# A change to a kernel

A Trainium2 kernel in raw Bass. Each change is traced through the code before it is run; then its result is given, and at the end why.

## The inputs

The reference program's inputs, by name, type and shape:

~~~text
x: float32 [2, 512, 512]
ctx_512: float32 [2, 1024, 128]
g_xattn: float32 [1]
g_ffn: float32 [1]
L0_xattn_Wq: float32 [2048, 512]
L0_xattn_w_kc_q: float32 [16, 128, 384]
L0_xattn_w_kc_kv: float32 [16, 128, 128]
L0_xattn_W_qr: float32 [16, 384, 64]
L0_xattn_W_kr: float32 [16, 128, 64]
L0_xattn_Wo: float32 [512, 2048]
L0_ffn_w1: float32 [2048, 512]
L0_ffn_g1: float32 [512]
L0_ffn_w2: float32 [2048, 512]
L0_ffn_g2: float32 [512]
L0_ffn_w3: float32 [512, 2048]
L0_ffn_g3: float32 [2048]
~~~

## The kernel

This version passes the check below. Parts that the changes do not touch are left out, as marked.

~~~python
from contextlib import ExitStack
import numpy as np
import concourse.bass as bass
from concourse import mybir
ALU = mybir.AluOpType
ACT = mybir.ActivationFunctionType
F32 = mybir.dt.float32
F32R = mybir.dt.float32r
BF16 = mybir.dt.bfloat16
FP8 = mybir.dt.float8e4
I32 = mybir.dt.int32
I16 = mybir.dt.int16
AX_X = mybir.AxisListType.X
P = 128
BATCH, SEQ, DIM = 2, 512, 512
LCTX, DC = 1024, 128
HEADS, HK, DCQ, R = 16, 128, 384, 64
FF = 2048
TOK = BATCH * SEQ
TT = TOK // P
ST = SEQ // P
LT = LCTX // P
DT = DIM // P
# ... lines 24 to 27 left out
WPARTS = 4
WHALF = FF // 2
# ... lines 30 to 34 left out
SCORE_STEP = {3: (1, 1), 7: (2, 0)}
# ... lines 36 to 47 left out
    {0: ("m",), 2: ("a",), 4: ("out", 3, 0), 5: ("out", 3, 1), 6: ("b", 0)},
    {0: ("b", 1), 2: ("q", 0), 4: ("out", 0, 0), 5: ("out", 0, 1)},
    {0: ("k", 0, 0), 1: ("k", 0, 1), 4: ("out", 1, 0), 5: ("out", 1, 1)},
    {0: ("k", 1, 0), 1: ("q", 1), 2: ("k", 1, 1), 4: ("out", 2, 0), 5: ("out", 2, 1)},
# ... lines 52 to 57 stand in the diff
        behind = task[0] in ("m", "a", "k", "q")
        return not (first and before or last and behind)
    early = last and w == 3
    return {c - early: task for c, task in SIDE[w].items() if wanted(task)}
PROLOGUE_TASKS = [("m",), ("a",), ("k", 0, 0), ("k", 0, 1), ("q", 0, 0), ("q", 0, 1), ("q", 1), ("k", 1, 0), ("k", 1, 1)]
CTX_BANK = 3
PRO_BANK = (0, 1, CTX_BANK, 0, 2, 0, CTX_BANK, 0, CTX_BANK)
PRO_INDEX = {t: i for i, t in enumerate(PROLOGUE_TASKS)}
WARM_PRODUCTS = 11
LN1_GROUPS = (slice(0, 2), slice(2, 4), slice(4, 8))
def orders(first, last):
    seq = [t for w in range(4) for _, t in sorted(side_tasks(w, first, last).items())]
    skip = 2 if first else 0
    return {t: i + skip for i, t in enumerate(seq)}
def task_before(variant, w, c):
    if c == 0 and w == 0:
        return None
    return side_tasks(w if c else w - 1, variant == "first", variant == "last").get((c - 1) % LT)
ORDER = {"first": orders(True, False), "mid": orders(False, False), "last": orders(False, True)}
# ... lines 77 to 86 stand in the diff
    return HI_PER_PAIR * p + (HI_BASE + HI_ORDER[variant][task])
BANKS = 3
PLACES = 51
def bank_users(first, last):
    users = []
    for w in range(4):
        side = side_tasks(w, first, last)
# ... lines 94 to 98 left out
USERS = {v: bank_users(v == "first", v == "last") for v in ("first", "mid", "last")}
PLACE0 = {"first": PLACES - 1 - len(USERS["first"]), "mid": 0, "last": 0}
PLACE = {v: {u: PLACE0[v] + i for i, u in enumerate(us)} for v, us in USERS.items()}
assert len(USERS["mid"]) <= PLACES and USERS["first"][-3:] == USERS["mid"][-3:]
def bank_of(variant, user):
    return PLACE[variant][user] % BANKS
def bank_before(variant, user):
    at = PLACE[variant][user] - BANKS
    if at < PLACE0[variant]:
        if variant == "first":
            return None, False
        at += PLACES
        mid = USERS["mid"]
        return (mid[at], True) if at < len(mid) else (None, False)
    return USERS[variant][at - PLACE0[variant]], False
def build(nc, A):
    with ExitStack() as ctx:
        def sb(name, shape, dt=F32):
            return ctx.enter_context(nc.sbuf_tensor(name, shape, dt))
        def pst(name, shape, dt=F32):
            return ctx.enter_context(nc.psum_tensor(name, shape, dt))
        def sem(name):
            return ctx.enter_context(nc.semaphore(name))
# ... lines 122 to 127 stand in the diff
        silu_warm = small[:, 24:25]
        w_mean = small[:, 48:51]
        w_eps = small[:, 51:54]
        W_INV = 54
# ... lines 132 to 144 left out
        f_scr = small[:, 190:208]
        ln2_rstd = small[:, 208:216]
        ln2_nbias = small[:, 216:224]
# ... lines 148 to 157 stand in the diff
        k_lo = sa("k_lo", [P, BATCH, LCTX], F32R)
        q_hi = sa("q_hi", [P, BATCH, SEQ], F32R)
        q_lo = sa("q_lo", [P, BATCH, SEQ], F32R)
        wq_s = sa("wq_s", [P, 2, DIM])
# ... lines 162 to 169 stand in the diff
        wkr_s = sa("wkr_s", [P, 2, R])
        kv_hi = sa("kv_hi", [P, BATCH, LT, DC], F32R)
        kv_lo = sa("kv_lo", [P, BATCH, LT, DC], F32R)
        et_hi = sa("et_hi", [P, ET_RING, NF], F32R)
        et_lo = sa("et_lo", [P, ET_RING, NF], F32R)
        ctx_hi = sa("ctx_hi", [P, 2, SEQ], F32R)
        ctx_lo = sa("ctx_lo", [P, 2, SEQ], F32R)
        b_hi = sa("b_hi", [P, 2, DIM], F32R)
        b_lo = sa("b_lo", [P, 2, DIM], F32R)
        wkv_s = sa("wkv_s", [P, 2, DC])
        wo_s = sa("wo_s", [P, 2, DIM])
# ... lines 181 to 184 left out
        q12T = sb("q12T", [P, 2, 2, DT, P], BF16)
# ... lines 186 to 189 left out
        h_f = sb("h_f", [P, 2, FF])
        hg = sb("hg", [P, 2, FF])
        junk_h = sb("junk_h", [P, FF])
        qn3 = sb("qn3", [P, 2, FF], I16)
        q3T = sb("q3T", [P, 2, FF // P, P], BF16)
# ... lines 195 to 213 left out
        XT_BANK = (ps_s4[:, 0, :], ps_s4[:, 1, :], ps_b[:, 1, :], ps_b[:, 2, :], ps_ctx[:, :], ps_b[:, 1, :], ps_b[:, 2, :], ps_b[:, 0, :])
        KVT_BANK = (ps_s4[:, 2, :], ps_s4[:, 3, :], ps_b[:, 1, :], ps_b[:, 2, :])
        xn = E[:, 1, :, :].rearrange("p a b -> p (a b)").rearrange("p (t d) -> p t d", d=DIM)
# ... lines 217 to 222 stand in the diff
        ld_const, ld_gate = sem("ld_const"), sem("ld_gate")
        ld_qw, ld_kr, ld_bw, ld_g, ld_g3 = (sem(n) for n in ("ld_qw", "ld_kr", "ld_bw", "ld_g", "ld_g3"))
        ld_w = [sem("ld_w0"), sem("ld_w1")]
        dve_pro, pow_done, xnt_psum, xnt_copied = (sem(n) for n in ("dve_pro", "pow_done", "xnt_psum", "xnt_copied"))
        xn_dve, xn_pool = sem("xn_dve"), sem("xn_pool")
        kv0_front, kv0_back, kv1_ready = (sem(n) for n in ("kv0_front", "kv0_back", "kv1_ready"))
# ... lines 229 to 234 stand in the diff
        scores_done, max_done, exp_done, inv_done, scaled = (
            sem(n) for n in ("scores_done", "max_done", "exp_done", "inv_done", "scaled"))
        et_done, ethi_done, et_split, pv_done, ctxhi_done, ctx_done = (
            sem(n) for n in ("et_done", "ethi_done", "et_split", "pv_done", "ctxhi_done", "ctx_done"))
        pool_passed, pe_passed, dve_passed, act_passed = (sem(n) for n in ("pool_passed", "pe_passed", "dve_passed", "act_passed"))
        w_taken, w_total, mean_chain, w_tanh_ready = (
            sem(n) for n in ("w_taken", "w_total", "mean_chain", "w_tanh_ready"))
        x_dram = A["x"].rearrange("(t p) d -> p t d", p=P)
        out_dram = A["out"].rearrange("(t p) d -> p t d", p=P)
        ctx_dram = A["ctx"].rearrange("(b p l) d -> p b l d", p=P, b=BATCH)
        trig_dram = A["trig"].rearrange("c (p l) d -> p c l d", p=P)
        block = ctx.enter_context(nc.Block())
        LAST_SIDE = SIDE_PER_PAIR * 7 + SIDE_BASE + len(ORDER["last"])
        def rope_parts(eng, b, ls):
            half = DC // 2
            def pairs(x, lo, hi):
                return x[:, b, ls, lo:hi].rearrange("p l (i two) -> p l i two", two=2)
            def table(c, lo, hi):
                n = (hi - lo) // 2
                return trig[:, c, ls, lo // 2:hi // 2].rearrange("p l (i o) -> p l i o", o=1)\
                    .broadcast_to([P, ls.stop - ls.start, n, 2])
            return (lambda: eng.tensor_tensor(pairs(rot, 0, half), pairs(kv_raw, half, DC), table(1, 0, half), ALU.mult),
                    lambda: eng.tensor_tensor(pairs(rot, half, DC), pairs(kv_raw, 0, half), table(1, half, DC), ALU.mult),
                    lambda: eng.tensor_tensor(pairs(kv_raw, 0, DC), pairs(kv_raw, 0, DC), table(0, 0, DC), ALU.mult),
                    lambda: eng.tensor_tensor(kv_raw[:, b, ls, :], kv_raw[:, b, ls, :], rot[:, b, ls, :], ALU.add))
        FRONT, BACK, WHOLE = slice(0, LT // 2), slice(LT // 2, LT), slice(0, LT)
        def is0(p):
            return isinstance(p, int) and p == 0
# ... lines 263 to 266 left out
        y_ready, yg_ready, yam_ready, yms_ready, yrms_ready, yfac_chain, q12_ready, ydeq_ready = (
            sem(n) for n in ("y_ready", "yg_ready", "yam_ready", "yms_ready", "yrms_ready",
                             "yfac_chain", "q12_ready", "ydeq_ready"))
        t12_done, q12T_ready, gate_done, up_done, sil_done, h_done, hg_done, ham_ready = (
            sem(n) for n in ("t12_done", "q12T_ready", "gate_done", "up_done", "sil_done", "h_done", "hg_done",
                             "ham_ready"))
        hms_ready, hms_scaled, hrms_ready, hfac_chain, q3_ready, t3_done, et_free = (
            sem(n) for n in ("hms_ready", "hms_scaled", "hrms_ready", "hfac_chain", "q3_ready",
                             "t3_done", "et_free"))
        hdeq_ready, q3_half, hsq_done = sem("hdeq_ready"), sem("q3_half"), sem("hsq_done")
        mm3_done, side_read, stored, ffn_chain, atanh_dve, atanh_act, ln2_var, ln2_done, ln2_bias = (
            sem(n) for n in ("mm3_done", "side_read", "stored", "ffn_chain", "atanh_dve", "atanh_act", "ln2_var",
# ... lines 279 to 310 left out
        def ffn_sp(sp):
# ... lines 312 to 316 left out
            with sp.Fori(0, TT) as t:
                sp.wait_ge(side_read, t + (SIDE_READ0 + 1))
                sp.dma_start(out_dram[:, bass.ds(t, 1), :], x_sb[:, bass.ds(t, 1), :]).then_inc(stored, 16)
# ... lines 320 to 340 left out
        def hidden_root(pool, t, k):
# ... lines 342 to 344 left out
            nc.gpsimd.tensor_scalar(ms, ms, 1.0 / FF, RMS_EPS, ALU.mult, ALU.add).then_inc(hms_scaled, 1)
# ... lines 346 to 400 left out
        def ffn_pe_early(pe, w, c):
            if (w, c) in TURN_AT:
                if TURN_AT[w, c][0] < 0:
                    pe.wait_ge(exp_done, ST * UNITS)
# ... lines 405 to 472 left out
        def norm_act(act, t, k):
# ... lines 474 to 476 left out
            nc.scalar.activation(y_f[:, k, :], x_tile(t + 2), ACT.Identity, bias=small[:, bass.ds(t + 218, 1)],
                                 scale=small[:, bass.ds(t + 210, 1)]).then_inc(y_ready, 1)
# ... lines 479 to 484 left out
        def turned_rows(act, t, k):
            act.wait_ge(t12_done, t + 2)
            copy_act(q12T[:, 1 - k, :, :, :].rearrange("p i c s -> p (i c s)"), t12_bank(t).bitcast(I16)).then_inc(q12T_ready, 1)
        def hidden_square(act, t, k):
# ... lines 489 to 491 left out
            nc.scalar.activation(junk_h[:, :], h_f[:, k, :], ACT.Square, accum_out=h_ms[:, k:k + 1]).then_inc(hms_ready, 1)
# ... lines 493 to 503 left out
        def ffn_act(act):
            t3 = ps_et.rearrange("p a b -> p (a b)").bitcast(I16).rearrange("p (a c) -> p a c", a=2)
            def step(t, k, mm=False, norm=False, turn=False, quant=False, out=False):
                if norm and t > 2:
                    norm_act(act, t, k)
                for c in range(HC):
# ... lines 510 to 515 left out
                    if out and c in T3_AT:
                        a = T3_AT.index(c)
                        act.wait_ge(t3_done, 2 * t + (a - 3))
                        copy_act(q3T[:, k, 8 * a:8 * a + 8, :].rearrange("p c s -> p (c s)"), t3[:, a, :]).then_inc(et_free, 1)
# ... lines 520 to 536 left out
            def square_part(c):
# ... lines 538 to 540 left out
                nc.scalar.activation(junk_h[:, c * NF:(c + 1) * NF], h_f[:, LAST % 2, c * NF:(c + 1) * NF], ACT.Square,
                                     accum_out=h_sq4[:, c:c + 1]).then_inc(hsq_done, 1)
# ... lines 543 to 548 left out
            def copy_half(t, a):
                act.wait_ge(t3_done, 2 * t + (a + 1))
                copy_act(q3T[:, t % 2, 8 * a:8 * a + 8, :].rearrange("p c s -> p (c s)"), t3[:, a, :]).then_inc(et_free, 1)
# ... lines 552 to 565 left out
        def ln2_stats(dve, i):
            tiles = range(TT)[LN2_GROUPS[i]]
            if i < 3:
                dve.wait_ge(side_freed, side_index(7, "last", ("out", i, 1)) + 1)
# ... lines 570 to 651 left out
        def dve_last_outs(dve):
            for s in range(2):
                dve.wait_ge(side_done, LAST_SIDE + s + 1)
                x = x_sb[:, 6 + s, :]
                nc.vector.scalar_tensor_tensor(x, ps_b[:, s % 3, :], g_tanh[:, 0:1], x, ALU.mult, ALU.add)\
                    .then_inc(side_freed if s == 0 else side_read, 1)
# ... lines 658 to 691 left out
        def ffn_dve(dve):
# ... lines 693 to 709 left out
            def step(t, k, mm=False, norm=False, turn=False, quant=False, out=False):
# ... lines 711 to 760 left out
                if out and not (isinstance(t, int) and t == LAST):
# ... lines 762 to 778 left out
        def halves_before(p, mode):
            return SUM_HALVES * p if mode == "sum" else QUANT_HALVES * p + (SUM_HALVES - QUANT_HALVES) * SUM_PAIRS
        def load_q(sp, p):
            sp.dma_start(wkcq_s[:, :, :, :], A["wkcqT"][bass.ds(p, 1)].rearrange("o q h t k -> q (o h) t k")).then_inc(ld_qw, 16)
            sp.dma_start(wqr_s[:, :, :, :], A["wqr"][bass.ds(p, 1)].rearrange("o q h t r -> q (o h) t r")).then_inc(ld_qw, 16)
        def load_wq(sp, p):
            sp.dma_start(wq_s[:, :, :], A["wq"][bass.ds(p, 1)].rearrange("o h k d -> k (o h) d")).then_inc(ld_wq, 16)
        def load_kr(sp, p):
            sp.dma_start(wkr_s[:, :, :], A["wkr"][bass.ds(p, 1)].rearrange("o h d r -> d (o h) r")).then_inc(ld_kr, 16)
        def load_bw(sp, p):
            sp.dma_start(wkv_s[:, :, :], A["wkv"][bass.ds(p, 1)].rearrange("o h k d -> k (o h) d")).then_inc(ld_bw, 16)
            sp.dma_start(wo_s[:, :, :], A["woT"][bass.ds(p, 1)].rearrange("o h k d -> k (o h) d")).then_inc(ld_bw, 16)
        def sp_pair(sp, p, variant, mode):
            if is0(p):
                load_bw(sp, p)
            if variant != "last":
                sp.wait_ge(side_done, 2 if is0(p) else SIDE_PER_PAIR * p + (SIDE_BASE - SIDE_PER_PAIR + ORDER["mid"][("a",)] + 1))
                load_q(sp, p + 1)
# ... lines 797 to 799 left out
            if not is0(p):
                sp.wait_ge(side_done, SIDE_PER_PAIR * p + (SIDE_BASE - SIDE_PER_PAIR + ORDER["mid"][("b", 1)] + 1))
                load_bw(sp, p)
            if mode is None:
                return
            if is0(p):
                for ready in (kv0_front, kv0_back, kv1_ready):
                    sp.wait_ge(ready, 1)
            for g in range(SUM_HALVES if mode == "sum" else QUANT_HALVES):
                if not (is0(p) and g < 2):
                    sp.wait_ge(w_taken, halves_before(p, mode) + (g - 1))
                j, half = divmod(g, 2)
                row = p + WPARTS * j if mode == "sum" else WPARTS * p + (j - WPARTS * SUM_PAIRS)
                sp.dma_start(w_stage[:, half, :], A["wffn"][bass.ds(row, 1), :, half * WHALF:(half + 1) * WHALF]
                             .rearrange("o p f -> p (o f)")).then_inc(ld_w[half], 16)
        @block.sync
# ... lines 816 to 828 stand in the diff
            for p in range(4, 7):
                sp_pair(sp, p, "mid", "quant")
            sp_pair(sp, 7, "last", None)
            ffn_sp(sp)
        def pool_scale(pool, p, w, t):
            e = E[:, w % 2, t, :]
            k = (w % 2) * ST + t
            pool.wait_ge(inv_done, 16 * p + (4 * w + t + 1))
            pool.sem_inc(pool_passed, 1)
            nc.gpsimd.tensor_scalar(e, e, rowinv[:, k:k + 1], 1.0, ALU.mult, ALU.mult).then_inc(scaled, 1)
        def pool_unit(pool, p, w, last=False):
            for t in range(ST):
# ... lines 841 to 851 stand in the diff
            pool.dma_start(g_raw[:, 1:2], A["g_f"].partition_broadcast(P)).then_inc(ld_gate, 16)
            def root(i):
                cols = LN1_GROUPS[i]
                pool.wait_ge(ln_var, i + 1)
                nc.gpsimd.tensor_tensor(ln_rstd[:, cols], ln_eps[:, cols], minus_half[:, cols], ALU.pow).then_inc(pow_done, 1)
            def normed_row(t):
# ... lines 858 to 864 stand in the diff
            turn_a()
            turn_b().then_inc(rope_pool, 1)
            pool.wait_ge(rope_pool, 1)
# ... lines 868 to 880 stand in the diff
            normed_row(6)
            normed_row(7)
            pool.wait_ge(rope_pool, 4)
            add().then_inc(kv1_ready, 1)
# ... lines 885 to 891 stand in the diff
        def out_matmuls(into, u, s):
            for h in range(2):
                cols = slice((2 * s + h) * P, (2 * s + h + 1) * P)
                nc.tensor.matmul(into, ctx_hi[:, u % 2, cols], b_hi[:, h, :], start=(h == 0), stop=False)
                nc.tensor.matmul(into, ctx_lo[:, u % 2, cols], b_hi[:, h, :], start=False, stop=False)
                last = nc.tensor.matmul(into, ctx_hi[:, u % 2, cols], b_lo[:, h, :], start=False, stop=(h == 1))
            return last
        def query_rows(task):
            return slice(0, SEQ) if len(task) == 2 else slice(task[2] * SEQ // 2, (task[2] + 1) * SEQ // 2)
        def prologue_bank(i):
            return ps_ctx[:, :] if PRO_BANK[i] == CTX_BANK else ps_b[:, PRO_BANK[i], :]
        def side_matmuls(pe, p, variant, task, into, at=None):
            kind = task[0]
            q = p if at is not None else p + 1
            if kind == "m":
                pe.wait_ge(ld_qw, 32 * q + 32)
                if at is not None:
                    pe.wait_ge(mz_zeroed, 1)
                for h in range(2):
                    for t in range(QT):
                        rhs = wqr_s[:, h, t, :].rearrange("p (o r) -> p o r", o=1).broadcast_to([P, 2, R])
                        last = nc.tensor.matmul(into[:, h * P:(h + 1) * P].rearrange("p (o r) -> p o r", o=2),
                                                wkcq_s[:, h, t, :], rhs, start=(t == 0), stop=(t == QT - 1))
            elif kind == "a":
                pe.wait_ge(side_freed, 1 if at is not None else side_index(p, variant, ("m",)) + 1)
                pe.wait_ge(ld_wq, 16 * q + 16)
                for c in range(DT):
                    for h in range(2):
                        last = nc.tensor.matmul(into[:, c * P:(c + 1) * P], wq_s[:, h, c * P:(c + 1) * P],
                                                mz[:, h, :], start=(h == 0), stop=(h == 1))
            elif kind == "k":
                _, b, j = task
                pe.wait_ge(wk_ready, 1 if at is not None else p + 2)
                if at is not None:
                    pe.wait_ge(kvt_ready, 2 * b + j + 1)
                cols = slice(j * NF, (j + 1) * NF)
                wh = wk_hi[:, :, :].rearrange("p a r -> p (a r)")
                wl = wk_lo[:, :, :].rearrange("p a r -> p (a r)")
                nc.tensor.matmul(into, wh, kvT_hi[:, b, cols], start=True, stop=False)
                nc.tensor.matmul(into, wl, kvT_hi[:, b, cols], start=False, stop=False)
                last = nc.tensor.matmul(into, wh, kvT_lo[:, b, cols], start=False, stop=True)
            elif kind == "q":
                b, rows = task[1], query_rows(task)
# ... lines 935 to 945 stand in the diff
                last = nc.tensor.matmul(into, wkv_s[:, h, :], wo_s[:, h, :], start=True, stop=True)
            else:
                _, u, s = task
                if u == 0 and s == 0:
                    pe.wait_ge(side_freed, side_index(p, variant, ("b", 1)) + 1)
                pe.wait_ge(ctx_done, 4 * p if u == 3 else 4 * p + u + 1)
                last = out_matmuls(into, u, s)
            last.then_inc(side_done, 1)
        def score_matmuls(pe, p, w, s):
            if not (is0(p) and w == 0 and s == 0):
                pe.wait_ge(exp_done, 16 * p + (4 * w + 2 * s))
            b, half = divmod(w, 2)
            rows = slice((2 * half + s) * P, (2 * half + s + 1) * P)
            for j in range(2):
                cols = slice(j * NF, (j + 1) * NF)
                for i, (q, k) in enumerate(((q_hi, k_hi), (q_hi, k_lo), (q_lo, k_hi))):
                    for h in range(HEADS_AT_ONCE):
                        head = slice(h * R, (h + 1) * R)
                        last = nc.tensor.matmul(ps_s[:, h, cols], q[head, b, rows], k[head, b, cols],
# ... lines 965 to 967 left out
        def pv_matmuls(pe, p, w, c):
            pe.wait_ge(et_split, 32 * p + (8 * w + c + 1))
            if c == 0 and not (is0(p) and w == 0):
# ... lines 971 to 976 left out
        def wait_bank(pe, p, variant, user):
            before, earlier = bank_before(variant, user)
            if before is None:
                if variant == "first" and bank_of(variant, user) == 0:
                    pe.wait_ge(side_freed, PRO_INDEX["k", 1, 0] + 1)
            elif before[0] == "turn":
                pe.wait_ge(et_split, 32 * p + (8 * before[1] + before[2] + 1 - (32 if earlier else 0)))
            elif earlier:
                pe.wait_ge(side_freed, side_index(p, "mid", before) + (1 - SIDE_PER_PAIR))
            else:
                pe.wait_ge(side_freed, side_index(p, variant, before) + 1)
        mean_psum = ps_b[:, (PLACES - 1) % BANKS, 0:24]
        def mean_matmul(pe):
# ... lines 990 to 992 left out
            pe.wait_ge(side_freed, side_index(3, "mid", before) + 1)
            nc.tensor.matmul(mean_psum, minus_half[:, 0:1].broadcast_to([P, P]), w_sum, start=True, stop=True).then_inc(w_total, 1)
        def pe_pair(pe, p, variant, mean=False):
            for w in range(4):
                tasks = side_tasks(w, variant == "first", variant == "last")
                for c in range(LT):
                    if c == 0:
                        pe.wait_ge(scaled, 16 * p + (4 * w + 4))
                    if is0(p) and w == 0 and c == 1:
                        pe.wait_ge(side_freed, len(PROLOGUE_TASKS))
# ... lines 1003 to 1005 left out
                    into = ps_b[:, bank_of(variant, ("turn", w, c)), :]
# ... lines 1007 to 1010 left out
                    ahead, half = SCORE_STEP.get(c, (4, 0))
                    if w + ahead < (4 if variant == "last" else 6) and ahead < 4:
                        if (w + ahead, half) == (2, 0) and not is0(p):
                            pe.wait_ge(side_freed, side_index(p, "mid", max(BATCH1, key=ORDER["mid"].get)) + (1 - SIDE_PER_PAIR))
                        elif (w + ahead, half) == (4, 0):
                            pe.wait_ge(side_freed, side_index(p, variant, max(BATCH0, key=ORDER[variant].get)) + 1)
# ... lines 1017 to 1025 left out
        def pe_last_out(pe, s):
            if s == 0:
                pe.wait_ge(et_split, LT * UNITS)
                pe.wait_ge(ctx_done, UNITS)
                pe.wait_ge(side_freed, LAST_SIDE)
            out_matmuls(ps_b[:, s % 3, :], 3, s).then_inc(side_done, 1)
        @block.tensor
        def _(pe):
            def task(i):
                side_matmuls(pe, 0, "first", PROLOGUE_TASKS[i], prologue_bank(i), at=i)
            def turn_kv(g, into):
                b, half = divmod(g, 2)
                pe.wait_ge(kv1_ready if b else (kv0_front, kv0_back)[half], 1)
                for l in range(4):
                    last = nc.tensor.transpose(into[:, l * P:(l + 1) * P], kv_raw[:, b, 4 * half + l, :], ident[:, :])
                last.then_inc(kvt_psum, 1)
            def turn_x(t, into):
                ready, count = {0: (xn_dve, 1), 1: (xn_dve, 2), 2: (xn_pool, 1), 3: (xn_pool, 2),
                                4: (xn_dve, 3), 5: (xn_dve, 4), 6: (xn_pool, 3), 7: (xn_pool, 4)}[t]
                pe.wait_ge(ready, count)
                for c in range(DT):
                    last = nc.tensor.transpose(into[:, c * P:(c + 1) * P], xn[:, t, c * P:(c + 1) * P], ident[:, :])
                last.then_inc(xnt_psum, 1)
            pe.wait_ge(mz_zeroed, 1)
            for _ in range(WARM_PRODUCTS):
# ... lines 1051 to 1061 stand in the diff
            turn_x(2, XT_BANK[2])
            pe.wait_ge(side_freed, 5)
            score_matmuls(pe, 0, 0, 0)
            turn_x(3, XT_BANK[3])
            task(5)
            turn_x(4, XT_BANK[4])
            score_matmuls(pe, 0, 0, 1)
            pe.wait_ge(xnt_copied, 4)
            turn_x(5, XT_BANK[5])
            turn_x(6, XT_BANK[6])
            pe.wait_ge(side_freed, 6)
            turn_x(7, XT_BANK[7])
            pe.wait_ge(xnt_copied, 6)
            turn_kv(2, KVT_BANK[2])
            pe.wait_ge(xnt_copied, 7)
# ... lines 1077 to 1080 left out
            pe.wait_ge(side_freed, 7)
            task(8)
            pe_pair(pe, 0, "first")
            with pe.Fori(1, 4) as p:
                pe_pair(pe, p, "mid")
            mean_matmul(pe)
            for p in range(4, 7):
                pe_pair(pe, p, "mid", mean=True)
# ... lines 1089 to 1092 left out
        def copy_act(out, in_):
            return nc.scalar.activation(out, in_, ACT.Copy)
        def side_high(act, p, variant, task, bank_in, at=None):
            idx = side_index(p, variant, task) if at is None else at
            act.wait_ge(side_done, idx + 1)
            kind = task[0]
            if kind == "k":
                _, b, j = task
                cols = slice(j * NF, (j + 1) * NF)
                last = copy_act(k_hi[:, b, cols], bank_in)
# ... lines 1103 to 1111 stand in the diff
                act.wait_ge(kv0_back, 1)
            else:
                act.wait_ge(kv1_ready, 1)
            copy_act(kv_hi[:, b, :, :], kv_raw[:, b, :, :]).then_inc(kvhi_ready, 1)
        def wk_high(act, ready):
            act.wait_ge(ld_kr, ready)
            copy_act(wk_hi[:, :, :], wkr_s[:, :, :]).then_inc(wkhi_ready, 1)
        def exp_tile(act, p, w, t):
            act.wait_ge(max_done, 16 * p + (4 * w + t + 1))
            k = (w % 2) * ST + t
            nc.scalar.activation(E[:, w % 2, t, :], ps_s[:, t % 2, :], ACT.Exp, bias=negmax[:, k:k + 1],
                                 accum_out=rowsum[:, k:k + 1]).then_inc(exp_done, 1)
        def ctx_high(act, p, w):
            act.wait_ge(pv_done, 32 * p + (8 * w + 8))
            copy_act(ctx_hi[:, w % 2, :], ps_ctx[:, :]).then_inc(ctxhi_done, 1)
        def sum_half(act, p, g):
            j, half = divmod(g, 2)
            if not (is0(p) and g == 0):
# ... lines 1130 to 1136 stand in the diff
            if g == 0:
                act.wait_ge(mean_chain, 4)
            act.wait_ge(ld_w[half], 8 * halves_before(p, "quant") + 16 * (j + 1))
            act.sem_inc(act_passed, 1)
            nc.scalar.activation(w_stage[:, half, :], w_stage[:, half, :], ACT.Tanh, scale=small[:, bass.ds(p + (W_INV - SUM_PAIRS), 1)])\
                .then_inc(w_tanh_ready, 1)
        def act_pair(act, p, variant, mode):
            g = 0
            for w in range(4):
                for c in range(LT):
                    if c == CTX_STEP and w:
                        ctx_high(act, p, w - 1)
                    elif c == CTX_STEP and variant != "first":
                        ctx_high(act, p - 1, 3)
                    task = task_before(variant, w, c)
                    if task and task[0] in HI_KINDS:
                        side_high(act, p, variant, task, ps_b[:, bank_of(variant, task), :])
                    act.wait_ge(et_done, 32 * p + (8 * w + c + 1))
                    copy_act(et_hi[:, c % ET_RING, :], ps_b[:, bank_of(variant, ("turn", w, c)), :]).then_inc(ethi_done, 1)
                    if c in EXP_STEP and not (variant == "last" and w == 3):
                        exp_tile(act, *next_unit(p, w), EXP_STEP[c])
                    if (w, c) == WK_AT and variant != "last":
# ... lines 1159 to 1164 stand in the diff
                    if c in TANH_STEPS[w] and mode == "quant":
                        tanh_half(act, p, g)
                        g += 1
                    if variant == "last":
# ... lines 1169 to 1176 stand in the diff
            def task(i):
                side_high(act, 0, "first", PROLOGUE_TASKS[i], prologue_bank(i), at=i)
            def kvt_high(g):
                b, half = divmod(g, 2)
                act.wait_ge(kvt_psum, g + 1)
# ... lines 1182 to 1193 stand in the diff
            xnt_copy(3)
            exp_tile(act, 0, 0, 0)
            exp_tile(act, 0, 0, 1)
# ... lines 1197 to 1201 left out
            kvt_high(2)
            kvt_high(3)
# ... lines 1204 to 1209 left out
            act_pair(act, 0, "first", "sum")
            with act.Fori(1, 4) as p:
                act_pair(act, p, "mid", "sum")
            for p in range(4, 7):
                act_pair(act, p, "mid", "quant")
            act_pair(act, 7, "last", None)
            silu(act, 0, 0, 3)
            ctx_high(act, 7, 3)
            ffn_act(act)
        def lo_part(out, full, hi):
# ... lines 1220 to 1234 stand in the diff
                last = lo_part(k_lo[:, b, cols], bank_in, k_hi[:, b, cols])
            elif kind == "q":
                rows = query_rows(task)
                last = lo_part(q_lo[:, task[1], rows], bank_in[:, 0:rows.stop - rows.start], q_hi[:, task[1], rows])
            elif kind == "b":
                last = lo_part(b_lo[:, task[1], :], bank_in, b_hi[:, task[1], :])
            else:
# ... lines 1242 to 1247 stand in the diff
        def wk_low(dve, ready):
            dve.wait_ge(wkhi_ready, ready)
            lo_part(wk_lo[:, :, :], wkr_s[:, :, :], wk_hi[:, :, :]).then_inc(wk_ready, 1)
        def max_tile(dve, p, w, t):
            dve.wait_ge(scores_done, 16 * p + (4 * w + t + 1))
            k = (w % 2) * ST + t
            nc.vector.tensor_reduce(negmax[:, k:k + 1], ps_s[:, t % 2, :], AX_X, ALU.max, negate=True).then_inc(max_done, 1)
        def inv_tile(dve, p, w, t):
            dve.wait_ge(exp_done, 16 * p + (4 * w + t + 1))
            k = (w % 2) * ST + t
            nc.vector.reciprocal(rowinv[:, k:k + 1], rowsum[:, k:k + 1]).then_inc(inv_done, 1)
        def ctx_low(dve, p, w):
            dve.wait_ge(ctxhi_done, 4 * p + (w + 1))
            lo_part(ctx_lo[:, w % 2, :], ps_ctx[:, :], ctx_hi[:, w % 2, :]).then_inc(ctx_done, 1)
        def round_half(dve, p, g):
            j, half = divmod(g, 2)
# ... lines 1264 to 1269 stand in the diff
        def dve_pair(dve, p, variant, mode):
            g = 0
            for w in range(4):
                scores = not (variant == "last" and w == 3)
                for c in range(LT):
# ... lines 1275 to 1277 left out
                    elif c == CTX_STEP and variant != "first":
# ... lines 1279 to 1285 left out
                    lo_part(et_lo[:, c % ET_RING, :], ps_b[:, bank_of(variant, ("turn", w, c)), :], et_hi[:, c % ET_RING, :])\
# ... lines 1287 to 1292 left out
                    if c in MAX_STEP and scores:
                        max_tile(dve, *next_unit(p, w), MAX_STEP[c])
                    if (w, c) == WK_AT and variant != "last":
# ... lines 1296 to 1301 stand in the diff
                    if variant == "last":
                        ffn_dve_early(dve, w, c)
        @block.vector
        def _(dve):
# ... lines 1306 to 1312 left out
            def stats(i):
                cols = LN1_GROUPS[i]
                for t in range(TT)[cols]:
                    if t % 2 == 0:
                        dve.wait_ge(ld_x[t // 2], 16)
                    last = nc.vector.bn_stats(ln_st[:, t, :], x_sb[:, t, :])
                link(last)
                for t in range(TT)[cols]:
                    last = nc.vector.bn_aggr(ln_mv[:, t, :], ln_st[:, t, :])
                link(last)
                nc.vector.tensor_scalar(ln_eps[:, cols], ln_mv[:, cols, 1], LN_EPS, None, ALU.add).then_inc(ln_var, 1)
            def negbias(i):
                cols = LN1_GROUPS[i]
                dve.wait_ge(pow_done, i + 1)
                nc.vector.scalar_tensor_tensor(ln_nbias[:, cols], ln_mv[:, cols, 0], -1.0, ln_rstd[:, cols], ALU.mult, ALU.mult)\
                    .then_inc(ln_bias, 1)
            def normed_row(t):
                nc.vector.tensor_scalar(xn[:, t, :], x_sb[:, t, :], ln_mv[:, t, 0:1], ln_rstd[:, t:t + 1],
                                        ALU.subtract, ALU.mult).then_inc(xn_dve, 1)
            def task(i):
                side_low(dve, 0, "first", PROLOGUE_TASKS[i], prologue_bank(i), at=i, hi_at=i - 2)
            def kvt_low(g):
                b, hf = divmod(g, 2)
# ... lines 1336 to 1345 stand in the diff
            turn_a()
            link(turn_b())
# ... lines 1348 to 1360 stand in the diff
            max_tile(dve, 0, 0, 0)
            max_tile(dve, 0, 0, 1)
            negbias(2)
            normed_row(4)
            inv_tile(dve, 0, 0, 0)
            normed_row(5)
# ... lines 1367 to 1379 left out
            dve_pair(dve, 0, "first", "sum")
            with dve.Fori(1, 4) as p:
                dve_pair(dve, p, "mid", "sum")
# ... lines 1383 to 1385 left out
            nc.vector.tensor_scalar(w_mean, w_mean, -2.0 / (DIM * FF), None, ALU.mult).then_inc(mean_chain, 1)
# ... lines 1387 to 1429 left out
~~~

## The check

Each version is built for the chip and then run in the instruction-level simulator with its race detector on. The run must end, and the outputs must be finite and agree with the reference within bounds. A version can fail by a data race, a semaphore race, a deadlock, NaN or inf, wrong values, a read of memory that it has not written, or a refusal by the build. The simulator fills memory that was never written with NaN and refuses most reads of bytes that still belong to an earlier tile.

## Change 1, to the kernel above

~~~diff
--- before.py
+++ after.py
@@ -52,6 +52,8 @@
 ]
 WK_AT = (1, 1)
 KV1_AT = (1, 6)
+XN_AT = ((0, 2), (0, 6), (1, 3), (1, 7))
+XN_LOAD_PAIR = 5
 def side_tasks(w, first, last):
     def wanted(task):
         before = task[:2] == ("out", 3)
@@ -77,10 +79,10 @@
 BATCH0, BATCH1 = ([("q", b), ("k", b, 0), ("k", b, 1)] for b in range(BATCH))
 SIDE_PER_PAIR = len(ORDER["mid"])
 SIDE_BASE = len(PROLOGUE_TASKS) - 2
-HI_KINDS = ("q", "k", "b")
+HI_KINDS = ("a", "q", "k", "b")
 HI_ORDER = {v: {t: i for i, t in enumerate([t for t in o if t[0] in HI_KINDS])} for v, o in ORDER.items()}
 HI_PER_PAIR = len(HI_ORDER["mid"])
-HI_BASE = sum(t[0] in HI_KINDS for t in PROLOGUE_TASKS)
+HI_BASE = sum(t[0] in HI_KINDS and t[0] != "a" for t in PROLOGUE_TASKS)
 def side_index(p, variant, task):
     return SIDE_PER_PAIR * p + (SIDE_BASE + ORDER[variant][task])
 def hi_index(p, variant, task):
@@ -122,6 +124,12 @@
         ident = sb("ident", [P, P])
         x_sb = sb("x_sb", [P, TT, DIM])
         small = sb("small", [P, 256])
+        with ExitStack() as place:
+            place.enter_context(nc.sbuf_tensor("first_matrix", [P, WPARTS, FF], FP8))
+            xnT1 = place.enter_context(nc.sbuf_tensor("xnT1", [P, 2, DT, SEQ], F32R))
+        with ExitStack() as place:
+            place.enter_context(nc.sbuf_tensor("first_matrices", [P, 2 * WPARTS, FF], FP8))
+            xnT1_full = place.enter_context(nc.sbuf_tensor("xnT1_full", [P, DT, SEQ], F32))
         wq8 = sb("wq8", [P, 3 * WPARTS, FF], FP8)
         E = sb("E", [P, 2, ST, LCTX])
         w_sum = small[:, 0:24]
@@ -148,10 +156,13 @@
         ln2_eps = small[:, 224:232]
         ln_nbias = small[:, 248:256]
         ln2_mv = small[:, 232:248].rearrange("p (t c) -> p t c", c=2)
+        with ExitStack() as place:
+            place.enter_context(nc.sbuf_tensor("xnT_high_place", [P, DT, SEQ], F32))
+            xnT0_full = place.enter_context(nc.sbuf_tensor("xnT0_full", [P, DT, SEQ], F32))
         att = ExitStack()
         def sa(name, shape, dt=F32):
             return att.enter_context(nc.sbuf_tensor(name, shape, dt))
-        xnT = sa("xnT", [P, DT, TOK])
+        xnT = sa("xnT", [P, 2, DT, SEQ], F32R)
         kvT_hi = sa("kvT_hi", [P, BATCH, LCTX], F32R)
         kvT_lo = sa("kvT_lo", [P, BATCH, LCTX], F32R)
         k_hi = sa("k_hi", [P, BATCH, LCTX], F32R)
@@ -162,8 +173,10 @@
         wkcq_s = sa("wkcq_s", [P, 2, QT, HK])
         wqr_s = sa("wqr_s", [P, 2, QT, R])
         w_stage = sa("w_stage", [P, 2, WHALF])
-        w_neg = sa("w_neg", [P, WHALF], BF16)
-        a_sb = sa("a_sb", [P, DT, P])
+        with ExitStack() as place:
+            a_full = place.enter_context(nc.sbuf_tensor("a_full", [P, DT, P], F32))
+        a_hi = sa("a_hi", [P, DT, P], F32R)
+        a_lo = sa("a_lo", [P, DT, P], F32R)
         mz = sa("mz", [P, 2, P])
         wk_hi = sa("wk_hi", [P, 2, R], F32R)
         wk_lo = sa("wk_lo", [P, 2, R], F32R)
@@ -217,6 +230,8 @@
         early = wq8[:, :, :].rearrange("p a b -> p (a b)").bitcast(F32)
         kv_raw = early[:, 0:BATCH * LCTX].rearrange("p (b l d) -> p b l d", b=BATCH, d=DC)
         rot = early[:, BATCH * LCTX:2 * BATCH * LCTX].rearrange("p (b l d) -> p b l d", b=BATCH, d=DC)
+        XNT, XNT_FULL = (xnT, xnT1), (xnT0_full, xnT1_full)
+        xn_dram = nc.dram_tensor("xn_split", (BATCH, P, 2 * DT * SEQ), F32R, kind="Internal").ap()
         trig = w_stage[:, 0, 0:LT * DC].rearrange("p (c l d) -> p c l d", c=2, d=DC // 2)
         ld_x = [sem("ld_x" + str(i)) for i in range(TT // 2)]
         ld_ctx, ld_trig, ld_wq = [sem("ld_ctx0"), sem("ld_ctx1")], sem("ld_trig"), sem("ld_wq")
@@ -229,6 +244,7 @@
         ln_var, ln_bias, rope_pool, kvlo_ready = (sem(n) for n in ("ln_var", "ln_bias", "rope_pool", "kvlo_ready"))
         kvhi_ready, kvt_psum, kvthi_ready, kvt_ready = (
             sem(n) for n in ("kvhi_ready", "kvt_psum", "kvthi_ready", "kvt_ready"))
+        xn_high, xn_split, xn_kept, ld_xn = (sem(n) for n in ("xn_high", "xn_split", "xn_kept", "ld_xn"))
         gate_ready, mz_zeroed = sem("gate_ready"), sem("mz_zeroed")
         side_done, side_hi, side_freed = sem("side_done"), sem("side_hi"), sem("side_freed")
         wkhi_ready, wk_ready = sem("wkhi_ready"), sem("wk_ready")
@@ -816,13 +832,13 @@
         def _(sp):
             def load_x(i):
                 sp.dma_start(x_sb[:, 2 * i:2 * i + 2, :], x_dram[:, 2 * i:2 * i + 2, :]).then_inc(ld_x[i], 16)
+            sp.dma_start(trig, trig_dram).then_inc(ld_trig, 16)
             load_x(0)
-            sp.dma_start(trig, trig_dram).then_inc(ld_trig, 16)
             sp.wait_ge(ld_qw, 32)
             load_x(1)
+            sp.dma_start(kv_raw[:, 1, :, :], ctx_dram[:, 1, :, :]).then_inc(ld_ctx[1], 16)
             load_x(2)
             load_x(3)
-            sp.dma_start(kv_raw[:, 1, :, :], ctx_dram[:, 1, :, :]).then_inc(ld_ctx[1], 16)
             sp_pair(sp, 0, "first", "sum")
             with sp.Fori(1, 4) as p:
                 sp_pair(sp, p, "mid", "sum")
@@ -841,11 +857,25 @@
                 pool_scale(pool, p, w, t)
                 if last:
                     ffn_pool_early(pool, t)
+        def keep_xn(pool, b):
+            pool.wait_ge(xn_split, 2 * b + 2)
+            pool.dma_start(xn_dram[b], XNT[b][:, :, :, :].rearrange("p i c s -> p (i c s)")).then_inc(xn_kept, 16)
+        def load_xn(pool, p, b):
+            pool.wait_ge(side_done, side_index(p, "mid", ("q", 1 - b)) + 1)
+            pool.wait_ge(xn_kept, 16 * BATCH)
+            pool.dma_start(xnT[:, :, :, :].rearrange("p i c s -> p (i c s)"), xn_dram[b]).then_inc(ld_xn, 16)
         def pool_pair(pool, p, last=False):
             for w in range(4 - last):
                 if last and w == 2:
                     ln2_root(pool, 0)
                 pool_unit(pool, *next_unit(p, w), last=last and w == 2)
+                if is0(p) and w >= 2:
+                    keep_xn(pool, w - 2)
+                reloads = isinstance(p, int) and p >= XN_LOAD_PAIR and not last
+                if reloads and w == 1:
+                    load_xn(pool, p, 1)
+                if reloads and w == 3 and p == XN_LOAD_PAIR:
+                    load_xn(pool, p, 0)
         @block.gpsimd
         def _(pool):
             pool.dma_start(g_raw[:, 0:1], A["g_x"].partition_broadcast(P)).then_inc(ld_gate, 16)
@@ -858,7 +888,6 @@
                 pool.wait_ge(ln_bias, 1 if t < ST else 2)
                 nc.gpsimd.tensor_scalar(xn[:, t, :], x_sb[:, t, :], ln_rstd[:, t:t + 1], ln_nbias[:, t:t + 1],
                                         ALU.mult, ALU.add).then_inc(xn_pool, 1)
-            root(0)
             pool.wait_ge(ld_ctx[0], 16)
             pool.wait_ge(ld_trig, 16)
             turn_a, turn_b, scale, add = rope_parts(nc.gpsimd, 0, BACK)
@@ -868,13 +897,14 @@
             scale().then_inc(rope_pool, 1)
             pool.wait_ge(rope_pool, 2)
             add().then_inc(kv0_back, 1)
-            root(1)
-            normed_row(2)
-            normed_row(3)
+            root(0)
             pool.wait_ge(ld_ctx[1], 16)
             turn_a, turn_b, scale, add = rope_parts(nc.gpsimd, 1, WHOLE)
             turn_a()
             turn_b().then_inc(rope_pool, 1)
+            root(1)
+            normed_row(2)
+            normed_row(3)
             pool.wait_ge(rope_pool, 3)
             scale().then_inc(rope_pool, 1)
             root(2)
@@ -885,7 +915,9 @@
             for t in range(ST):
                 pool_scale(pool, 0, 0, t)
             pool_pair(pool, 0)
-            with pool.Fori(1, 7) as p:
+            with pool.Fori(1, XN_LOAD_PAIR) as p:
+                pool_pair(pool, p)
+            for p in range(XN_LOAD_PAIR, 7):
                 pool_pair(pool, p)
             pool_pair(pool, 7, last=True)
             ffn_pool(pool)
@@ -935,11 +967,22 @@
                 if at is not None:
                     pe.wait_ge(side_freed, 2)
                     pe.wait_ge(xnt_copied, (b * SEQ + rows.stop) // P)
-                elif b == 0:
-                    pe.wait_ge(side_freed, side_index(p, variant, ("a",)) + 1)
-                for c in range(DT):
-                    last = nc.tensor.matmul(into[:, 0:rows.stop - rows.start], a_sb[:, c, :],
-                                            xnT[:, c, b * SEQ + rows.start:b * SEQ + rows.stop], start=(c == 0), stop=(c == DT - 1))
+                    for c in range(DT):
+                        last = nc.tensor.matmul(into[:, 0:rows.stop - rows.start], a_full[:, c, :],
+                                                XNT_FULL[b][:, c, rows], start=(c == 0), stop=(c == DT - 1))
+                else:
+                    if b == 0:
+                        pe.wait_ge(side_freed, side_index(p, variant, ("a",)) + 1)
+                    if variant == "first":
+                        pe.wait_ge(xn_split, 2 * b + 2)
+                    reloaded = isinstance(p, int) and p >= XN_LOAD_PAIR
+                    if reloaded and (p, b) != (XN_LOAD_PAIR, 0):
+                        pe.wait_ge(ld_xn, 16 * (2 * (p - XN_LOAD_PAIR) + b))
+                    x = XNT[0 if reloaded else b]
+                    for c in range(DT):
+                        nc.tensor.matmul(into, a_hi[:, c, :], x[:, 0, c, :], start=(c == 0), stop=False)
+                        nc.tensor.matmul(into, a_lo[:, c, :], x[:, 0, c, :], start=False, stop=False)
+                        last = nc.tensor.matmul(into, a_hi[:, c, :], x[:, 1, c, :], start=False, stop=(c == DT - 1))
             elif kind == "b":
                 h = task[1]
                 pe.wait_ge(ld_bw, 32 * p + 32)
@@ -1051,11 +1094,11 @@
                 nc.tensor.matmul(ps_ctx[:, 0:2 * P], mz[:, 0, :], mz[:, :, :].rearrange("p a b -> p (a b)"), start=True, stop=True)
             task(0)
             pe.wait_ge(ld_const, 16)
-            turn_x(0, XT_BANK[0])
-            turn_x(1, XT_BANK[1])
             turn_kv(0, KVT_BANK[0])
             turn_kv(1, KVT_BANK[1])
             task(1)
+            turn_x(0, XT_BANK[0])
+            turn_x(1, XT_BANK[1])
             task(2)
             task(3)
             task(4)
@@ -1103,9 +1146,20 @@
             elif kind == "q":
                 rows = query_rows(task)
                 last = copy_act(q_hi[:, task[1], rows], bank_in[:, 0:rows.stop - rows.start])
+            elif kind == "a":
+                last = copy_act(a_hi[:, :, :].rearrange("p c r -> p (c r)"), bank_in)
             else:
                 last = copy_act(b_hi[:, task[1], :], bank_in)
             last.then_inc(side_hi, 1)
+        def xn_half(i):
+            b, h = divmod(i, 2)
+            part = slice(h * DT // 2, (h + 1) * DT // 2)
+            return tuple(x.rearrange("p c s -> p (c s)") for x in (XNT[b][:, 0, part, :], XNT[b][:, 1, part, :], XNT_FULL[b][:, part, :]))
+        def xn_high_part(act, i):
+            hi, _, full = xn_half(i)
+            if i == 2:
+                act.wait_ge(kv1_ready, 1)
+            copy_act(hi, full).then_inc(xn_high, 1)
         def kv_high(act, b):
             if b == 0:
                 act.wait_ge(kv0_front, 1)
@@ -1130,7 +1184,7 @@
                 act.wait_ge(w_taken, halves_before(p, "sum") + g)
             act.wait_ge(ld_w[half], 8 * halves_before(p, "sum") + 16 * (j + 1))
             at = p * 2 + (8 * j + half)
-            nc.scalar.activation(w_neg[:, :], w_stage[:, half, :], ACT.Abs, accum_out=w_sum[:, bass.ds(at, 1)])\
+            nc.scalar.activation(w_stage[:, half, :], w_stage[:, half, :], ACT.Abs, accum_out=w_sum[:, bass.ds(at, 1)])\
                 .then_inc(w_taken, 1)
         def tanh_half(act, p, g):
             j, half = divmod(g, 2)
@@ -1159,6 +1213,8 @@
                         wk_high(act, 16 * p + 32)
                     if (w, c) == KV1_AT and variant == "first":
                         kv_high(act, 1)
+                    if (w, c) in XN_AT and variant == "first":
+                        xn_high_part(act, XN_AT.index((w, c)))
                     if c in SUM_STEPS[w] and mode == "sum":
                         sum_half(act, p, g)
                         g += 1
@@ -1169,8 +1225,8 @@
                         ffn_act_early(act, w, c)
         @block.scalar
         def _(act):
+            act.dma_start(kv_raw[:, 0, :, :], ctx_dram[:, 0, :, :]).then_inc(ld_ctx[0], 16)
             act.dma_start(ident[:, :], A["ident"]).then_inc(ld_const, 16)
-            act.dma_start(kv_raw[:, 0, :, :], ctx_dram[:, 0, :, :]).then_inc(ld_ctx[0], 16)
             load_q(act, 0)
             load_kr(act, 0)
             load_wq(act, 0)
@@ -1182,12 +1238,13 @@
                 copy_act(kvT_hi[:, b, half * NF:(half + 1) * NF], KVT_BANK[g]).then_inc(kvthi_ready, 1)
             def xnt_copy(t):
                 act.wait_ge(xnt_psum, t + 1)
-                copy_act(xnT[:, :, t * P:(t + 1) * P], XT_BANK[t].rearrange("p (c s) -> p c s", c=DT)).then_inc(xnt_copied, 1)
+                b, rows = t // ST, slice(t % ST * P, (t % ST + 1) * P)
+                copy_act(XNT_FULL[b][:, :, rows], XT_BANK[t].rearrange("p (c s) -> p c s", c=DT)).then_inc(xnt_copied, 1)
             wk_high(act, 16)
+            kvt_high(0)
+            kvt_high(1)
             xnt_copy(0)
             xnt_copy(1)
-            kvt_high(0)
-            kvt_high(1)
             for i in (2, 3, 4):
                 task(i)
             xnt_copy(2)
@@ -1220,15 +1277,17 @@
             return nc.vector.tensor_tensor(out, full, hi.bitcast(F32), ALU.subtract)
         def side_low(dve, p, variant, task, bank_in, at=None, hi_at=None):
             kind = task[0]
-            if kind in HI_KINDS:
+            if kind in HI_KINDS and not (kind == "a" and at is not None):
                 dve.wait_ge(side_hi, (hi_index(p, variant, task) if at is None else hi_at) + 1)
             else:
                 dve.wait_ge(side_done, (side_index(p, variant, task) if at is None else at) + 1)
             if kind == "m":
                 nc.vector.tensor_copy(mz[:, 0, 0:R], bank_in[:, 0:R])
                 last = nc.vector.tensor_copy(mz[:, 1, R:P], bank_in[:, P:P + R])
+            elif kind == "a" and at is not None:
+                last = nc.vector.tensor_copy(a_full[:, :, :].rearrange("p c r -> p (c r)"), bank_in)
             elif kind == "a":
-                last = nc.vector.tensor_copy(a_sb[:, :, :].rearrange("p c r -> p (c r)"), bank_in)
+                last = lo_part(a_lo[:, :, :].rearrange("p c r -> p (c r)"), bank_in, a_hi[:, :, :].rearrange("p c r -> p (c r)"))
             elif kind == "k":
                 _, b, j = task
                 cols = slice(j * NF, (j + 1) * NF)
@@ -1242,6 +1301,10 @@
                 x = x_sb[:, 2 * task[1] + task[2], :]
                 last = nc.vector.scalar_tensor_tensor(x, bank_in, g_tanh[:, 0:1], x, ALU.mult, ALU.add)
             last.then_inc(side_freed, 1)
+        def xn_low_part(dve, i):
+            hi, lo, full = xn_half(i)
+            dve.wait_ge(xn_high, i + 1)
+            lo_part(lo, full, hi).then_inc(xn_split, 1)
         def kv_low(dve, b):
             dve.wait_ge(kvhi_ready, b + 1)
             lo_part(kv_lo[:, b, :, :], kv_raw[:, b, :, :], kv_hi[:, b, :, :]).then_inc(kvlo_ready, 1)
@@ -1264,6 +1327,9 @@
             rounded = halves_before(p, "quant") - SUM_HALVES * SUM_PAIRS
             dve.wait_ge(w_tanh_ready, rounded + (g + 1))
             dve.wait_ge(w_taken, halves_before(p, "quant") + g)
+            if p == XN_LOAD_PAIR and g == 0:
+                dve.wait_ge(side_done, side_index(p - 1, "mid", ("q", 1)) + 1)
+                dve.wait_ge(xn_kept, 16 * BATCH)
             dve.sem_inc(dve_passed, 1)
             nc.vector.tensor_scalar(wq8[:, WPARTS * (p - SUM_PAIRS) + j, half * WHALF:(half + 1) * WHALF], w_stage[:, half, :],
                                     MAGIC, MAGIC, ALU.add, ALU.subtract, saturate=False).then_inc(w_taken, 1)
@@ -1296,6 +1362,8 @@
                         wk_low(dve, p + 2)
                     if (w, c) == KV1_AT and variant == "first":
                         kv_low(dve, 1)
+                    if (w, c) in XN_AT and variant == "first":
+                        xn_low_part(dve, XN_AT.index((w, c)))
                     if quant:
                         round_half(dve, p, g)
                         g += 1
@@ -1336,10 +1404,6 @@
                 cols = slice(hf * NF, (hf + 1) * NF)
                 dve.wait_ge(kvthi_ready, g + 1)
                 lo_part(kvT_lo[:, b, cols], KVT_BANK[g], kvT_hi[:, b, cols]).then_inc(kvt_ready, 1)
-            stats(0)
-            dve.wait_ge(pow_done, 1)
-            normed_row(0)
-            normed_row(1)
             dve.wait_ge(ld_ctx[0], 16)
             dve.wait_ge(ld_trig, 16)
             turn_a, turn_b, scale, add = rope_parts(nc.vector, 0, FRONT)
@@ -1348,13 +1412,17 @@
             link(scale())
             add().then_inc(kv0_front, 1)
             task(0)
-            stats(1)
+            stats(0)
             wk_low(dve, 1)
             kvt_low(0)
+            dve.wait_ge(pow_done, 1)
+            normed_row(0)
+            normed_row(1)
             kvt_low(1)
+            task(1)
+            stats(1)
+            task(2)
             negbias(1)
-            task(1)
-            task(2)
             task(3)
             task(4)
             stats(2)
~~~

### Trace

1. Hunks in order.
- Constants: `XN_AT`, `XN_LOAD_PAIR = 5`. `HI_KINDS` gains "a"; `HI_BASE` leaves the prologue "a" out.
- SBUF: `xnT1` and `xnT1_full` overlay `wq8`; `xnT0_full` overlays `xnT`, now F32R with hi and lo planes. `w_neg` and `a_sb` go; `a_hi` and `a_lo` come, with `a_full` over `a_hi`.
- New DRAM `xn_split`; new semaphores `xn_high`, `xn_split`, `xn_kept`, `ld_xn`.
- SP and Activation loads are reordered.
- Pool: `keep_xn`, `load_xn`, later roots, loop 1..4 followed by static 5 and 6.
- PE: the q product becomes three F32R products in pairs; the prologue order changes.
- ACT: "a" high part, `xn_high_part`, `Abs` in place, kvt copies first.
- DVE: `a_lo`, `xn_low_part`, a guard in `round_half`, a reordered prologue.

2. Space. `xnT` was 4·1024·4 = 16384 bytes and is now 2·4·512·4 = 16384. `w_neg` (2048) plus `a_sb` (2048) equals `a_hi` plus `a_lo`. The overlays close before their hosts open: 8 KiB + 16 KiB = 24 KiB, exactly `wq8`; 16 KiB for `xnT`. Peak use does not grow.

3. Overlay in `wq8`, in KiB: `kv_raw` 0–8, `rot` 8–16, `xnT1` hi 8–16, lo 16–24, `xnT1_full` 16–24. `xnt_copy(4..7)` fills 16–24, which `early` never uses. Does ACT's hi write meet live `rot`? Part i = 2 has `act.wait_ge(kv1_ready, 1)`, covering Pool's batch 1 use. The batch 0 halves reach ACT through `kvt_psum`, since `turn_kv` waits on `kv0_front` and `kv0_back`. Nothing live is overwritten.

4. The low part is written over the full values. `lo` and `full` are the same addresses element by element. PE's readers are prologue tasks 4, 5 and 6; DVE passed `side_low` for them, whose `side_hi` follows `side_done`. ACT's read of that part comes before `xn_high`, and DVE waits `xn_high, i + 1`. ACT reading its own `xnt_copy` output has passed `side_done` for q tasks that waited on `xnt_copied`, so the read-after-write is carried by semaphores.

5. `side_hi` counts. Prologue highs are k00, k01, q00, q01, q1, k10, k11: 7, so `HI_BASE` = 7, and `hi_at = i - 2` makes DVE wait for 1 at task 2 and 7 at task 8. Each mid pair has a, two b, two q, four k: 9. Pair 0's "a" has index 7, so DVE waits 8, ACT's eighth increment. The prologue "a" takes the `side_done` branch by `not (kind == "a" and at is not None)`. In the last pair "a" is absent from both lists. The counts agree.

6. `a_full` and `a_hi` share bytes. ACT writes `a_hi` after `side_done` of pair 0's "a"; PE finished the prologue q products earlier, and matmuls complete in program order as the Trainium skill's tensor-engine page states. In later pairs the same `side_done` follows the preceding q1. PE's q0 waits `side_freed` of "a", which DVE raises after `side_hi`; q1 comes later on PE. Both halves are ready before use.

7. Prologue deadlock? DVE: rope, task 0, `stats(0)` (`ln_var` 1), `wk_low`, `kvt_low(0)`, then `pow_done` 1. Pool reaches `root(0)` after `kv0_back`, which needs only `ld_ctx[0]`, `ld_trig` and its own counts. PE runs task 0, `turn_kv(0)`, `turn_kv(1)`, task 1, then `turn_x(0)`, which needs `xn_dve` 1. ACT does kvt 0 and 1 before the x copies, matching PE. DVE then does `kvt_low(1)`, task 1, `stats(1)` (`ln_var` 2), task 2, `negbias(1)`. Pool's `root(1)` needs `ln_var` 2 and `ld_ctx[1]`; its `normed_row(2)` needs `ln_bias` 1. Task 4 on PE needs `side_freed` 2 and `xnt_copied` 2, neither behind `negbias(1)`. No cycle appears.

8. PSUM in that order. KVT banks are `ps_s4` 2 and 3; XT banks 0 and 1 are `ps_s4` 0 and 1. The first scores follow task 3 (`kvt_ready` 2) and task 4 (`xnt_copied` 2), so every reader is finished.

9. Pair 0 splitting. Parts 0 and 1 fall at (0,2) and (0,6); PE's q0 at (1,2) waits `xn_split` 2. Parts 2 and 3 fall at (1,3) and (1,7); q1 at (3,1) waits 4. In each step ACT and DVE place the part after the exp/max work, so DVE's wait meets an ACT instruction not held by a later DVE one.

10. Keeping. `keep_xn` waits `xn_split` 2, then 4; both DMAs raise `xn_kept` to 32. Two DMAs share this semaphore, but every waiter asks for the full 32, so partial counts cannot mislead. Float32r DMA is a cast allowed only from GpSimd by the Trainium skill's DMA page, and both DMAs are issued from `pool`.

11. Reload values. Pair 5 q0 uses resident batch 0. `load_xn(5,1)` waits q0's `side_done`, and q1 waits 16·(0+1) = 16. `load_xn(5,0)` waits q1; pair 6 q0 waits 32. `load_xn(6,1)` follows q0; q1 waits 48. Could Pool wait on PE while PE waits on Pool? After w = 1 Pool has scaled unit (5,2), whose second scores come at (1,3), after q0 at (1,2). After w = 3, unit (6,0)'s second scores at (3,3) follow q1 at (3,1). PE's q1 needs only the load issued after unit (5,2), which needs no later product. It runs through.

12. `wq8` against `xnT1`. Pair 4 rounds into 0–8 KiB, pair 5 into 8–16, pair 6 into 16–24. At pair 5, g = 0, DVE waits for pair 4's q1 `side_done` and `xn_kept` 32. The last PE reader of `XNT[1]` is that q1, because `reloaded` selects `xnT` from 5 on.

13. `Abs` in place: SP reloads a half after `w_taken`, raised by that activation, and the only value kept is `accum_out`. `trig` in half 0 is protected by SP's three kv waits at p = 0.

14. Precision: hi·hi, lo·hi and hi·lo drop only lo·lo, the same scheme as the scores. The `DT` loop starts at c = 0 on the first product alone and stops on the last. Some aliasing by later FFN tiles is in left-out lines; the total extent of this block is unchanged.

15. Weighing: the riskiest new access is DVE's pair 5 write over `xnT1`, closed by `dve.wait_ge(side_done, side_index(p - 1, "mid", ("q", 1)) + 1)` with `xn_kept`. Next is the `xnT` reload, closed by `load_xn`'s two waits and PE's `ld_xn`. No fault was found; the forecast is a pass, with residual doubt over builder rules for float32r DMA and an internal DRAM tensor.

Verdict before the run: it passes the check (chance of passing: 80 in 100).

### Result

The version passed the check.

## Why change 1 passed

A near version read memory that it had not written, or went out of bounds:

~~~text
RuntimeError: Attempt to read data for sbuf tensor xnT (id: 18) accessed memory that's potentially conflicting with
  - xnT_load (line 163, 
~~~

From that version to this one (the hunks that bear on the fault; 4 others are left out):

~~~diff
--- before.py
+++ after.py
@@ -160,6 +160,4 @@
             place.enter_context(nc.sbuf_tensor("xnT_high_place", [P, DT, SEQ], F32))
             xnT0_full = place.enter_context(nc.sbuf_tensor("xnT0_full", [P, DT, SEQ], F32))
-        with ExitStack() as place:
-            xnT_load = place.enter_context(nc.sbuf_tensor("xnT_load", [P, 2 * DT * SEQ], F32))
         att = ExitStack()
         def sa(name, shape, dt=F32):
@@ -234,5 +232,5 @@
         rot = early[:, BATCH * LCTX:2 * BATCH * LCTX].rearrange("p (b l d) -> p b l d", b=BATCH, d=DC)
         XNT, XNT_FULL = (xnT, xnT1), (xnT0_full, xnT1_full)
-        xn_dram = nc.dram_tensor("xn_split", (BATCH, P, 2 * DT * SEQ), F32, kind="Internal").ap()
+        xn_dram = nc.dram_tensor("xn_split", (BATCH, P, 2 * DT * SEQ), F32R, kind="Internal").ap()
         trig = w_stage[:, 0, 0:LT * DC].rearrange("p (c l d) -> p c l d", c=2, d=DC // 2)
         ld_x = [sem("ld_x" + str(i)) for i in range(TT // 2)]
@@ -807,8 +805,4 @@
             sp.dma_start(wkv_s[:, :, :], A["wkv"][bass.ds(p, 1)].rearrange("o h k d -> k (o h) d")).then_inc(ld_bw, 16)
             sp.dma_start(wo_s[:, :, :], A["woT"][bass.ds(p, 1)].rearrange("o h k d -> k (o h) d")).then_inc(ld_bw, 16)
-        def load_xn(sp, p, b):
-            sp.wait_ge(xn_kept, 16 * BATCH)
-            sp.wait_ge(side_done, side_index(p, "mid", ("q", 1 - b)) + 1)
-            sp.dma_start(xnT_load[:, :], xn_dram[b]).then_inc(ld_xn, 16)
         def sp_pair(sp, p, variant, mode):
             if is0(p):
@@ -872,4 +858,11 @@
                 if last:
                     ffn_pool_early(pool, t)
+        def keep_xn(pool, b):
+            pool.wait_ge(xn_split, 2 * b + 2)
+            pool.dma_start(xn_dram[b], XNT[b][:, :, :, :].rearrange("p i c s -> p (i c s)")).then_inc(xn_kept, 16)
+        def load_xn(pool, p, b):
+            pool.wait_ge(side_done, side_index(p, "mid", ("q", 1 - b)) + 1)
+            pool.wait_ge(xn_kept, 16 * BATCH)
+            pool.dma_start(xnT[:, :, :, :].rearrange("p i c s -> p (i c s)"), xn_dram[b]).then_inc(ld_xn, 16)
         def pool_pair(pool, p, last=False):
             for w in range(4 - last):
~~~

The easiest place to break is the reload of `xnT`. Its bytes are reached under more than one SBUF name, and the simulator refuses most reads of bytes that another tensor wrote last. That rule comes from the check and the message.

The line that keeps it right is `pool.dma_start(xnT[:, :, :, :].rearrange("p i c s -> p (i c s)"), xn_dram[b])`. It writes all 16384 bytes per partition under `xnT`, the name the q matmuls read through `XNT[0 if reloaded else b]`.

The near version allocated `xnT_load` over the same place and loaded with `sp.dma_start(xnT_load[:, :], xn_dram[b])`. Its message names a read of `xnT` that conflicts with `xnT_load`. The reader is likely pair 5's q1, the first product after a reload; the message is cut before any instruction.

Writing `xnT` directly means a float32r destination. The Trainium skill's DMA page says that this always casts, and that casting DMAs are issued only from GpSimd. That agrees with `xn_dram` becoming `F32R`, the load moving from SP to Pool, and `keep_xn` being issued there too.

Two other overlays stay consistent: `xnT0_full` and `a_full` are written and read under their own names before `xnT` and `a_hi` overwrite them.

The trace in hindsight. The forecast was right. Steps 10 and 11 decided most of it: recounted, `xn_kept` reaches 32 and the `ld_xn` waits are 16, 32 and 48, each with its load already free to issue. The gap is in steps 11 and 15. They close the reload by semaphores alone and never ask under which name its bytes are written, which is what the near version failed on; step 10 did see the float32r casts on `pool`. Step 11's unit numbers rest on `next_unit`, and step 12's byte ranges on `SUM_PAIRS`, neither of them printed in definition. The pass settles step 15's doubt about the builder accepting float32r DMAs and the internal DRAM tensor; no run on a chip is shown.

To carry over. When a change overlays SBUF tensors by hand and reloads one by DMA, check that the DMA writes under the same tensor name that later instructions read, as well as its semaphores. If that DMA's destination is written as float32r, check that the DMA is issued from GpSimd.
